# A change to a kernel

A Trainium2 kernel in raw Bass. Each change is traced through the code before it is run; then its result is given, and at the end why.

## The inputs

From the reference program:

~~~python
kernel_name = 'mk_prb_d1_jaxref_r8_94a32c'
~~~

The reference program's inputs, by name, type and shape:

~~~text
L0_attn_x: float32 [4, 1024, 128]
L0_attn_Wq: float32 [128, 128]
L0_attn_Wk: float32 [128, 64]
L0_attn_Wv: float32 [128, 64]
L0_attn_memory: float32 [64, 64]
L0_attn_memory_norm: float32 [64]
L0_attn_memory_weight: float32 [1]
L0_ffn_gw1: float32 [32, 128]
L0_ffn_gb1: float32 [32]
L0_ffn_gw2: float32 [8, 32]
L0_ffn_gb2: float32 [8]
L0_ffn_qWm: float32 [128, 128]
L0_ffn_qU: float32 [8, 128, 16]
L0_ffn_qS: float32 [8, 16]
L0_ffn_qV: float32 [8, 16, 128]
L0_ffn_qb: float32 [128]
L0_ffn_kWm: float32 [128, 128]
L0_ffn_kU: float32 [8, 128, 16]
L0_ffn_kS: float32 [8, 16]
L0_ffn_kV: float32 [8, 16, 128]
L0_ffn_kb: float32 [128]
L0_ffn_vWm: float32 [128, 128]
L0_ffn_vU: float32 [8, 128, 16]
L0_ffn_vS: float32 [8, 16]
L0_ffn_vV: float32 [8, 16, 128]
L0_ffn_vb: float32 [128]
L0_ffn_oWm: float32 [128, 128]
L0_ffn_oU: float32 [8, 128, 16]
L0_ffn_oS: float32 [8, 16]
L0_ffn_oV: float32 [8, 16, 128]
L0_ffn_ob: float32 [128]
~~~

## The kernel

This version passes the check below. Parts that the changes do not touch are left out, as marked.

~~~python
import concourse.bass as bass
from concourse import mybir
from contextlib import ExitStack
FP32 = mybir.dt.float32
BF16 = mybir.dt.bfloat16
ALU = mybir.AluOpType
ACT = mybir.ActivationFunctionType
AX = mybir.AxisListType
def attention_mix_kernel(nc, x, w_attn, w_main, u_t, v_er, s_er, b_qkv, b_o, g_w1, g_b1, g_w2, g_b2,
                         mem_aug, mem_w, ident_in, before_in, out):
    B, S, D = x.shape
    E = g_w2.shape[1]
    GH = g_w1.shape[1]
    HD = 8
    NH = D // HD
    T = S // 128
    J = 4
    HG = NH // J
    RG = 2 * HG
    RU = 2 * RG
    NG = B * RG
    NU = 2 * NG
    HQ = S // 2
    ST = HQ // 128
    GC = J * HD
    MW = D // 2 + 1
    SCALE = float(HD) ** -0.5
    EPS = 1e-5
    PARTS = 3
    KR = 6 * HD
    Q_RUNS = [(0, 3, 0), (3, 2, 0), (5, 1, 0)]
    K_RUNS = [(0, 3, 0), (3, 2, 1), (5, 1, 2)]
    LOADS = 2 * (len(Q_RUNS) + len(K_RUNS))
    SHIFTS = 8
    JOB = 16 * PARTS
    q_parts = nc.dram_tensor("q_parts", (NG, J, PARTS, HD, S), BF16, kind="Internal").ap()
    k_parts = nc.dram_tensor("k_parts", (NG, J, PARTS, HD, S), BF16, kind="Internal").ap()
    ctx = ExitStack()
    with ctx:
        def sb(name, shape, dt=FP32):
            return ctx.enter_context(nc.sbuf_tensor(name, shape, dt))
        def sem(name):
            return ctx.enter_context(nc.semaphore(name))
# ... lines 44 to 58 left out
        before = sb("before", [1, E, E])
        bn_st = sb("bn_st", [128, B * T, 6])
        bn_mv = sb("bn_mv", [128, B * T, 2])
        rstd = sb("rstd", [128, 3, B * T])
# ... lines 63 to 67 left out
        gate_h = sb("gate_h", [GH, 2 * GH])
# ... lines 69 to 91 left out
        v_now = sb("v_now", [128, 2, T, J, 32])
        exp_q = sb("exp_q", [128, 2, 2, S], BF16)
        exp_k = sb("exp_k", [128, 2, J, S], BF16)
        max_q = sb("max_q", [128, 2, J, S], BF16)
        max_k = sb("max_k", [128, 2, 2, S], BF16)
# ... lines 97 to 99 left out
        p_exp = sb("p_exp", [128, 2, J, HQ])
# ... lines 101 to 106 left out
        psum = ctx.enter_context(nc.psum_tensor("psum", [128, 8 * 512], FP32))
        def bank(n, k=1):
            return psum[:, n * 512:(n + k) * 512]
        x_first = sem("x_first")
        x_rest = sem("x_rest")
        w_first = sem("w_first")
        w_loaded = sem("w_loaded")
        init_step = sem("init_step")
        init_done = sem("init_done")
        ln_step = sem("ln_step")
        ln_done = sem("ln_done")
        ones_step = sem("ones_step")
        w_scaled = sem("w_scaled")
        pow_in = sem("pow_in")
        pow_out = sem("pow_out")
        xn_ready = sem("xn_ready")
        to_act = sem("to_act")
        act_took = sem("act_took")
# ... lines 125 to 144 left out
        first_split = sem("first_split")
        split_step = sem("split_step")
        first_stored = sem("first_stored")
        q_stored = sem("q_stored")
        k_stored = sem("k_stored")
        x_step = sem("x_step")
        max_loaded = sem("max_loaded")
        exp_loaded = sem("exp_loaded")
        shift_loaded = sem("shift_loaded")
        v_staged = sem("v_staged")
        scores_ready = sem("scores_ready")
        exp_done = sem("exp_done")
        pv_done = sem("pv_done")
        pv_evac = sem("pv_evac")
        ring_full = sem("ring_full")
        ring_free = sem("ring_free")
        maxima_turned = sem("maxima_turned")
        maxima_taken = sem("maxima_taken")
# ... lines 163 to 175 left out
        ACT_TAKES = 14
        GATE_STEPS = 12
        TAKE = {"x": 1, "q": 3, "k": 5, "v": 7}
        def take(name, part):
            return TAKE[name] + part % 2 + 6 * (part // 2)
        LEAD = T + T // 2 + 1
        FIRST, LAST = -LEAD, NU * T
        PERIOD = 4 * T
        ROW = RU * T
        LOOP_FROM = T
        ROUNDS = (LAST - LEAD - LOOP_FROM) // PERIOD
        LOOP_TO = LOOP_FROM + ROUNDS * PERIOD
        END = LAST + T // 2
        RR = ROW // PERIOD
        WORK = 2 * PERIOD
        def has_max(s):
            return 0 <= s + LEAD < LAST
        def has_scores(s):
            return 0 <= s < LAST
        def has_pv(s):
            return 0 <= s - 1 < LAST
        def has_shift(s):
            return s % T == 2 * T - LEAD and 0 <= s // T + 1 < NU
        def has_out(s):
            return s % T == 2 and 0 <= s // T - 1 < NU
        entry, entries_before, n = {}, {}, 0
        for s in range(FIRST, END):
            entries_before[s] = n
            for kind in ("max", "max2"):
                if has_max(s):
                    entry[kind, s] = n
                    n += 1
        n_entries = n
        PER_ROUND = entries_before[LOOP_FROM + PERIOD] - entries_before[LOOP_FROM]
        def pv_bank(unit):
            return bank(6 + unit % 2)
        def slot(e):
            return bank(2 + 2 * (e % 2), 2)
        def fixed(base, step):
            return base
        TENSOR = {5: ("x", 0), 6: ("x", 1), 7: ("hidden", 0), 12: ("logits", 0), 13: ("q", 0), 14: ("q", 1),
                  15: ("k", 0), 20: ("gates", 0), 21: ("k", 1), 22: ("v", 0), 23: ("v", 1), 29: ("memory", 0),
                  30: ("memory", 1), 31: ("memory", 2), 37: ("memory", 3), 38: ("weights", 0), 39: ("q", 2),
                  45: ("q", 3), 46: ("k", 2), 47: ("k", 3), 53: ("v", 2), 54: ("v", 3), 55: ("turn", 0),
                  61: ("turn", 1), 62: ("out", 0), 63: ("out", 1)}
        TENSOR_0 = {-13: ("hidden", 0), -12: ("logits", 0), -10: ("memory", 0), -9: ("memory", 1),
                    -8: ("memory", 2), -7: ("memory", 3), -5: ("gates", 0), -3: ("weights", 0), -2: ("q", 2),
                    -1: ("q", 3), 4: ("k", 2), 5: ("k", 3), 6: ("v", 2), 7: ("v", 3)}
        VECTOR = {0: [[("norm", 0)], []], 1: [[("norm", 1)], []], 4: [[("norm", 2)], [("norm", 3)]],
                  7: [[("hidden", 0)], []], 12: [[("gate", 1)], [("gate", 2)]], 13: [[("gate", 3)], [("gate", 4)]],
                  14: [[("gate", 5)], [("gate", 6)]], 15: [[("gate", 7)], [("gate", 8)]],
                  16: [[("gate", 9)], [("gate", 10)]], 17: [[("gate", 11)], [("gate", 12)]],
                  18: [[], [("gate", 13)]], 20: [[("gates", 0)], []], 21: [[("elu", 0)], []],
                  22: [[("elu", 1)], []], 23: [[("ug", 0), ("ug", 1)], [("ug", 2), ("ug", 3)]],
                  29: [[("memory", 0)], []], 30: [[("memory", 1)], []], 31: [[("memory", 2)], []],
                  37: [[("memory", 3)], []], 38: [[("weights", 0)], []], 48: [[("share", 0)], []],
                  49: [[("share", 1)], []], 51: [[("share", 2)], []], 52: [[("share", 3)], []],
                  62: [[("out", 0)], []], 63: [[("out", 1)], []]}
        VECTOR_0 = {-13: [[("hidden", 0)], []], -12: [[("gate", 1), ("elu", 0)], [("gate", 2)]],
                    -11: [[("gate", 3), ("elu", 1)], [("gate", 4)]], -10: [[("memory", 0), ("gate", 5)], [("gate", 6)]],
                    -9: [[("memory", 1), ("gate", 7)], [("gate", 8)]],
                    -8: [[("memory", 2), ("gate", 9)], [("gate", 10)]],
                    -7: [[("memory", 3), ("gate", 11)], [("gate", 12)]], -6: [[("gate", 13)], []],
                    -5: [[("gates", 0)], []], -4: [[("ug", 0), ("ug", 1), ("ug", 2), ("ug", 3)], []],
                    -3: [[("weights", 0)], []]}
        SCALAR = {13: [("gate exp", 0)], 16: [("neg", 0)], 18: [("tanh", 0)], 19: [("exp", 0)], 40: [("gather", 0)],
                  41: [("gather", 1)], 43: [("gather", 2)], 44: [("gather", 3)]}
        SCALAR_0 = {-11: [("gate exp", 0)]}
        OF_OUTPUT = ("turn", "out", "share", "gather")
        def first_row(b):
            return isinstance(b, int) and b == 0
        def wanted(work, b, o):
            return (o if work[0] in OF_OUTPUT else b) is not None
        def tensor_work(m, b, o):
            work = (TENSOR_0 if first_row(b) else TENSOR).get(m)
            return work if work and wanted(work, b, o) else None
        def stream(eng, substep, last):
            def rounds(count, index):
                with eng.Fori(0, count) as i:
                    for s in range(LOOP_FROM, LOOP_FROM + PERIOD):
                        substep(s, lambda base, step: index(i) * step + base, None, None, None)
            def work(b, o, at):
                for m in range(WORK):
                    substep(LOOP_FROM + m, at, m, b, o)
            for s in range(FIRST, LOOP_FROM):
                substep(s, fixed, s, 0, None)
            work(1, None, fixed)
            rounds(RR - 2, lambda i: i + 2)
            with eng.Fori(1, B - 1) as b:
                work(b + 1, b - 1, lambda base, step: b * (RR * step) + base)
                rounds(RR - 2, lambda i: b * RR + i + 2)
            done = (B - 1) * RR
            work(None, B - 2, lambda base, step: base + done * step)
            rounds(ROUNDS - done - 2, lambda i: i + (done + 2))
            for s in range(LOOP_TO, END):
                substep(s, fixed, None, None, None)
            last()
        def load_operand(eng, dst, slot_no, parts, group, runs, done):
            for h in range(2):
                rows = parts[group].rearrange("(p h) c d s -> h (c d) p s", h=2)[h]
                for block, count, part in runs:
                    at = 64 * h + HD * block
                    cols = slice(h, J, 2) if dst.shape[2] == J else slice(0, 2)
                    eng.dma_start(dst[at:at + HD * count, slot_no, cols, :],
                                  rows[HD * part:HD * (part + count)]).then_inc(done, 16)
        def store_parts(eng, k, b, done):
            for c, part in enumerate((part_hi[:, k, :], part_mid[:, k % 2, :], part_lo[:, k % 2, :])):
                dst, at = ((q_parts, c), (k_parts, PARTS - 1 - c))[k % 2]
                first = b * RG + (k // 2) * HG
                groups = slice(first, first + HG) if isinstance(b, int) else bass.ds(first, HG)
                eng.dma_start(dst[groups, :, at, :, :].rearrange("g j d s -> (g j) d s"), part).then_inc(done, 16)
        WEIGHTS = [(w_m[:, :, :], w_main), (u_sb[:, :, :], u_t), (v_sb[:, :, :], v_er), (s_sb[:, :], s_er),
# ... lines 288 to 292 left out
        def _(sp):
            for b in range(B):
                sp.dma_start(x_all[:, b * T:(b + 1) * T, :],
                             x[b].rearrange("(t p) d -> p t d", p=128)).then_inc(x_rest if b else x_first, 16)
            for k in range(2):
                sp.wait_ge(first_split, k + 1)
                store_parts(sp, k, 0, first_stored)
            sp.wait_ge(first_stored, 2 * JOB)
            sp.wait_ge(init_done, 7)
            for g in range(2):
                load_operand(sp, max_q, g, q_parts, g, Q_RUNS, max_loaded)
                load_operand(sp, max_k, g, k_parts, g, K_RUNS, max_loaded)
                if g == 0:
                    load_operand(sp, exp_q, 0, q_parts, 0, Q_RUNS, exp_loaded)
                    load_operand(sp, exp_k, 0, k_parts, 0, K_RUNS, exp_loaded)
            def place_shift(unit, g, at):
                sp.wait_ge(maxima_taken, at(unit + 1, 8))
                half = unit % 2
                for c, src in enumerate((shift_hi, shift_lo)):
                    for h in range(2):
                        row = 64 * h + KR + c
                        for p in range(2):
                            first = (2 * h + p) * ST
                            sp.dma_start(exp_q[row:row + 1, g % 2, p, half * HQ:(half + 1) * HQ],
                                         src[first:first + ST, half, :]).then_inc(shift_loaded, 16)
            place_shift(0, 0, fixed)
            def group(g, at):
                if g + 1 < NG:
                    sp.wait_ge(scores_ready, at(8 * T * g + 1, 32 * T))
                    load_operand(sp, exp_q, (g + 1) % 2, q_parts, at(g + 1, 4), Q_RUNS, exp_loaded)
                    load_operand(sp, exp_k, (g + 1) % 2, k_parts, at(g + 1, 4), K_RUNS, exp_loaded)
                place_shift(2 * g + 1, g, at)
                if g + 2 < NG:
                    sp.wait_ge(ring_full, at(entry["max", 2 * T * (g + 1) - LEAD] + 1, 2 * PER_ROUND))
                    if (g + 2) % HG == 0:
                        sp.wait_ge(q_stored, at(JOB * ((g + 2) // HG), JOB))
                        sp.wait_ge(k_stored, at(JOB * ((g + 2) // HG), JOB))
                    load_operand(sp, max_q, g % 2, q_parts, at(g + 2, 4), Q_RUNS, max_loaded)
                    load_operand(sp, max_k, g % 2, k_parts, at(g + 2, 4), K_RUNS, max_loaded)
                if g + 1 < NG:
                    place_shift(2 * g + 2, g + 1, at)
            group(0, fixed)
            turns = (NG - 3) // HG
            with sp.Fori(0, turns) as i:
                for g in range(1, 1 + HG):
                    group(g, lambda base, step: i * step + base)
            for g in range(1 + turns * HG, NG):
                group(g, fixed)
            for h in range(2):
                sp.wait_ge(out_summed, 2 * (B - 1) + h + 1)
                sp.dma_start(out[B - 1, h * HQ:(h + 1) * HQ].rearrange("(t p) d -> p t d", p=128),
                             mixed[:, h * ST:(h + 1) * ST, :]).then_inc(last_stored, 16)
            sp.wait_ge(last_stored, 32)
            sp.wait_ge(out_stored, 16 * (B - 1))
        @block.gpsimd
        def _(pool):
            pool.memset(half_power[:, :], -0.5).then_inc(init_step, 1)
            pool.wait_ge(init_step, 1)
            for part in (slice(0, T), slice(T, B * T)):
                pool.wait_ge(pow_in, 2 if part.start else 1)
                pool.tensor_tensor(rstd[:, 0, part], rstd[:, 1, part], half_power[:, part],
                                   ALU.pow).then_inc(pow_out, 1)
                if part.start:
                    break
                pool.memset(gate_h[:, :], 0.0).then_inc(init_done, 1)
                pool.memset(max_q[:, :, :, :].bitcast(FP32), 0.0).then_inc(init_done, 1)
                pool.memset(max_k[:, :, :, :].bitcast(FP32), 0.0).then_inc(init_done, 1)
                pool.memset(exp_q[:, :, :, :].bitcast(FP32), 0.0).then_inc(init_done, 1)
                pool.memset(v_now[:, :, :, :, :], 0.0).then_inc(init_step, 1)
                pool.wait_ge(init_step, 2)
                pool.memset(v_now[:, :, :, :, HD:HD + 1], 1.0).then_inc(init_done, 1)
            def split(k, b):
                q_or_k = (q_stored, k_stored)[k % 2]
                pool.wait_ge(hi_ready, b * 4 + (k + 1))
                pool.tensor_tensor(rest[:, :], full[:, k, :], part_hi[:, k, :], ALU.subtract)
                if isinstance(b, int) and b == 0:
                    pool.wait_ge(first_stored, 2 * JOB)
                else:
                    pool.wait_ge(q_or_k, b * (2 * JOB) + (k // 2 - 1) * JOB)
                pool.tensor_tensor(part_mid[:, k % 2, :], full[:, k, :], part_hi[:, k, :],
                                   ALU.subtract).then_inc(split_step, 1)
                n = 2 * k - 3
                pool.wait_ge(split_step, b * 8 + n)
                pool.tensor_tensor(part_lo[:, k % 2, :], rest[:, :], part_mid[:, k % 2, :],
                                   ALU.subtract).then_inc(split_step, 1)
                pool.wait_ge(split_step, b * 8 + (n + 1))
                pool.tensor_tensor(pass_on[:, 0:1], half_power[0:1, 0:1], half_power[0:1, 0:1], ALU.add)
                store_parts(pool, k, b, q_or_k)
            def add_memory(b):
                am = a_mem.rearrange("p t a c -> p t (a c)")
                pool.wait_ge(memory_taken, b * 4 + 4)
                pool.tensor_tensor(am, am, ob_row[:, :].unsqueeze(1).to_broadcast([128, T, D]),
                                   ALU.add).then_inc(x_step, 1)
                here = x_all[:, bass.ds(b * T, T), :]
                pool.wait_ge(x_step, b * 2 + 1)
                pool.wait_ge(w_loaded, 16 * len(WEIGHTS))
                pool.tensor_tensor(here, here, am, ALU.add).then_inc(x_step, 1)
            def mix(o):
                pool.wait_ge(mix_ready, o + 1)
                pool.wait_ge(x_step, o * 2 + 2)
                pool.wait_ge(w_loaded, 16 * len(WEIGHTS))
                pool.tensor_tensor(mixed[:, :, :], mixed[:, :, :], x_all[:, bass.ds(o * T, T), :],
                                   ALU.add).then_inc(x_mixed, 1)
            def store_out(o):
                pool.wait_ge(out_summed, o * 2 + 2)
                pool.tensor_tensor(pass_on[:, 1:2], half_power[0:1, 0:1], half_power[0:1, 0:1], ALU.add)
                pool.dma_start(out[o].rearrange("(t p) d -> p t d", p=128), mixed[:, :, :]).then_inc(out_stored, 16)
# ... lines 400 to 416 left out
        def _(act):
            act.dma_start(ident[:, :], ident_in).then_inc(w_first, 16)
            act.dma_start(w_a[:, :, :], w_attn).then_inc(w_first, 16)
            for dst, src in WEIGHTS:
                act.dma_start(dst, src).then_inc(w_loaded, 16)
            act.wait_ge(w_loaded, 16 * len(WEIGHTS))
            nc.scalar.activation(mw[:, 1:2], mw[:, 0:1], ACT.Exp, scale=-1.0).then_inc(gate_exp, 1)
            def empty(name, part, b, src):
                n = take(name, part)
                half = slice((part % 2) * HQ, (part % 2 + 1) * HQ)
                branch = part // 2
                if n == 3 and not first_row(b):
                    act.wait_ge(q_stored, b * (2 * JOB) - JOB)
                    act.wait_ge(k_stored, b * (2 * JOB) - JOB)
                    act.wait_ge(elu_ready, b)
                act.wait_ge(to_act, b * ACT_TAKES + n)
                if name == "x":
                    nc.scalar.activation(xnt[:, half], src, ACT.Identity,
                                         accum_out=pooled[:, part:part + 1]).then_inc(act_took, 1)
                elif name == "v":
                    tiles = slice((part % 2) * ST, (part % 2 + 1) * ST)
                    heads = v_all[:, bass.ds((b % 2) * RG + branch * HG, HG), tiles, :, :].rearrange(
                        "p g t j d -> p t g (j d)")
                    nc.scalar.activation(heads, src.rearrange("p (t g c) -> p t g c", t=ST, g=HG),
                                         ACT.Identity).then_inc(act_took, 1)
                else:
                    k = 2 * branch + (name == "k")
                    off = bias[:, k % 2:k % 2 + 1] if branch else 0.0
                    nc.scalar.activation(full[:, k, half], src, ACT.Identity, bias=off).then_inc(act_took, 1)
            def round_hi(name, part, b):
                k = 2 * (part // 2) + (name == "k")
                half = slice((part % 2) * HQ, (part % 2 + 1) * HQ)
                act.wait_ge(act_took, b * ACT_TAKES + take(name, part))
                done = nc.scalar.activation(part_hi[:, k, half], full[:, k, half], ACT.Identity)
                if part % 2:
                    done.then_inc(hi_ready, 1)
            def prepare(name, part, b, o):
                if name == "gate exp":
                    act.wait_ge(gate_step, b * GATE_STEPS + 2)
                    nc.scalar.activation(gate_e[:, :], logits[:, :], ACT.Exp,
                                         bias=gate_s[:, 0:1]).then_inc(gate_exp, 1)
                elif name == "neg":
                    act.wait_ge(act_took, b * ACT_TAKES + take("q", 1))
                    nc.scalar.activation(elu_a[:, :], full[:, 0, :], ACT.Relu, scale=-1.0).then_inc(neg_ready, 1)
                elif name == "tanh":
                    act.wait_ge(neg_ready, b + 1)
                    nc.scalar.activation(elu_t[:, :], elu_a[:, :], ACT.Tanh, scale=-0.5)
                elif name == "exp":
                    if not first_row(b):
                        act.wait_ge(x_step, b * 2)
                    nc.scalar.activation(elu_e[:, :], elu_a[:, :], ACT.Exp, scale=-1.0).then_inc(tanh_ready, 1)
                elif name == "gather":
                    gather(part, o)
# ... lines 470 to 475 left out
            def empty_turned(h, o, src):
                act.wait_ge(ct_ready, o * 2 + (h + 1))
                nc.scalar.activation(ctx_t[:, h * HQ:(h + 1) * HQ], src, ACT.Identity,
                                     bias=bias[:, 2:3]).then_inc(ct_evac, 1)
            def stage_v(g, at):
                nc.scalar.activation(v_now[:, g % 2, :, :, 0:HD], v_all[:, at(g, 2) % (2 * RG), :, :, :],
                                     ACT.Identity).then_inc(v_staged, 1)
            def last():
                o = B - 1
                act.wait_ge(elu_ready, B)
                for hg in range(HG):
                    act.wait_ge(heads_taken, o * RU + RU // 2 + 2 * hg + 2)
                    gather(hg, o)
                for h in range(2):
                    empty_turned(h, o, bank(2 + h))
            def substep(s, at, m, b, o):
                unit = s // T - 1
                work = tensor_work(m, b, o)
                for j in range(J):
                    if has_scores(s):
                        if j == 0 and s >= 2:
                            act.wait_ge(pv_done, at(s - 1, PERIOD))
                        n = J * s + j
                        act.wait_ge(scores_ready, at(n + 1, J * PERIOD))
                        nc.scalar.activation(p_exp[:, s % 2, j, :], bank(n % 2), ACT.Exp,
                                             scale=SCALE).then_inc(exp_done, 1)
                    if j == 1:
                        if s % (2 * T) == 2 and 0 <= s < LAST - 2 * T:
                            stage_v(s // (2 * T) + 1, at)
                        if work and work[0] in TAKE:
                            empty(*work, b, pv_bank(s // T + 1))
# ... lines 507 to 514 left out
                if s % T == 0 and 0 <= unit < NU:
                    act.wait_ge(pv_done, at(s, PERIOD))
                    nc.scalar.activation(pv_sb[:, unit % 2, :], bank(6 + unit % 2),
                                         ACT.Identity).then_inc(pv_evac, 1)
            for n, name in enumerate(("x", "q", "k")):
                for h in range(2):
                    empty(name, h, 0, bank(2 + 2 * n + h))
                    if n:
                        round_hi(name, h, 0)
            for name in ("neg", "tanh", "exp"):
                prepare(name, 0, 0, None)
            for h in range(2):
                empty("v", h, 0, bank(h))
            act.wait_ge(act_took, 8)
            act.wait_ge(init_done, 7)
            stage_v(0, fixed)
            stream(act, substep, last)
        @block.tensor
        def _(pe):
            def taken(name, part, b, o):
                if name in TAKE:
                    pe.wait_ge(act_took, b * ACT_TAKES + take(name, part))
                elif name == "hidden":
                    pe.wait_ge(hidden_ready, b + 1)
                elif name == "logits":
# ... lines 540 to 548 left out
                elif name == "out":
                    pe.wait_ge(out_summed, o * 2 + (part + 1))
            def prepare(name, part, b, o, dst):
                h, branch = part % 2, part // 2
                if name == "x":
# ... lines 554 to 557 left out
                elif name in ("q", "k"):
# ... lines 559 to 561 left out
                    w = (w_now if branch else w_a)[:, int(name == "k"), :]
                    nc.tensor.matmul(dst, w, xnt[:, h * HQ:(h + 1) * HQ], start=True, stop=True).then_inc(to_act, 1)
                elif name == "v":
                    w = (w_now if branch else w_a)[:, 2, :]
# ... lines 566 to 607 left out
                elif name == "out":
                    pe.wait_ge(ct_evac, o * 2 + (h + 1))
                    for t in range(ST):
                        rows = slice((h * ST + t) * 128, (h * ST + t + 1) * 128)
                        last = nc.tensor.matmul(dst[:, t * 128:(t + 1) * 128], ctx_t[:, rows], wo_all[:, o, :],
                                                start=True, stop=True)
                    last.then_inc(moe_ready, 1)
            def last():
                pe.wait_ge(ring_free, n_entries)
                for name in ("turn", "out"):
                    for h in range(2):
                        prepare(name, h, None, B - 1, bank((2 if name == "turn" else 4) + h))
            def claim(e, at):
                if e >= 2:
                    pe.wait_ge(ring_free, at(e - 1, PER_ROUND))
            def substep(s, at, m, b, o):
                unit, kt = s // T, s % T
                def before(*places):
                    for place in places:
# ... lines 627 to 646 left out
                def turn_maxima():
                    last_max = entry["max2", (unit + 2) * T - 1 - LEAD]
                    if unit >= 1:
                        pe.wait_ge(heads_taken, at(unit, 4))
                    pe.wait_ge(ring_free, at(last_max + 1, PER_ROUND))
                    nc.tensor.matmul(pv_bank(unit + 1)[0:16, 0:128], neg_max[:, (unit + 1) % 2, :], ident[:, :],
                                     start=True, stop=True).then_inc(maxima_turned, 1)
                def scores(j):
                    n = J * s + j
                    if n >= 2:
                        pe.wait_ge(exp_done, at(n - 1, J * PERIOD))
                    g, half = unit // 2, unit % 2
                    if kt == 0 and j == 0:
                        if half == 0:
                            pe.wait_ge(exp_loaded, at(16 * LOADS * (g + 1), 32 * LOADS))
                        pe.wait_ge(shift_loaded, at(16 * SHIFTS * (unit + 1), 64 * SHIFTS))
                    nc.tensor.matmul(bank(n % 2), exp_k[:, g % 2, j, kt * 128:(kt + 1) * 128],
                                     exp_q[:, g % 2, j // 2, half * HQ:(half + 1) * HQ],
                                     start=True, stop=True).then_inc(scores_ready, 1)
                def pv():
                    q = s - 1
                    u, t = q // T, q % T
                    pe.wait_ge(exp_done, at(J * s, J * PERIOD))
                    if t == 0 and before(*range(m - 2, m - 2 - T // 2, -1) if m is not None else ()):
                        taken(*before(*range(m - 2, m - 2 - T // 2, -1)), b, o)
                    if t == 0 and u % 2 == 0:
                        pe.wait_ge(v_staged, at(u // 2 + 1, 2))
                    for j in range(J):
                        last = nc.tensor.matmul(bank(6 + u % 2)[32 * j:32 * j + 32, :],
                                                v_now[:, (u // 2) % 2, t, j, :], p_exp[:, q % 2, j, :],
                                                start=(t == 0), stop=(t == T - 1))
                    last.then_inc(pv_done, 1)
                def maxima(h, kind):
                    e = entry[kind, s]
                    mu, mt = (s + LEAD) // T, (s + LEAD) % T
                    mg, half, p, t = mu // 2, mu % 2, mt // ST, mt % ST
                    claim(e, at)
                    if half == 0 and mt == 0 and kind == "max":
                        pe.wait_ge(max_loaded, at(16 * LOADS * max(mg + 1, 2), 32 * LOADS))
                    q0 = half * HQ + t * 128
                    for c in range(2):
                        mm = nc.tensor.matmul(slot(e)[:, c * HQ:(c + 1) * HQ],
                                              max_q[:, mg % 2, 2 * p + h, q0:q0 + 128],
                                              max_k[:, mg % 2, p, c * HQ:(c + 1) * HQ], start=True, stop=True)
                    mm.then_inc(ring_full, 1)
                if has_scores(s):
# ... lines 693 to 712 left out
            for n, name in enumerate(("x", "q", "k", "v")):
                for h in range(2):
                    prepare(name, h, 0, None, bank((2 + 2 * n + h) % 8))
            pe.wait_ge(act_took, 8)
            stream(pe, substep, last)
        @block.vector
        def _(dve):
            def statistics(part, k):
                for t in range(part.start, part.stop):
                    last = nc.vector.bn_stats(bn_st[:, t, :], x_all[:, t, :])
                last.then_inc(ln_step, 1)
                dve.wait_ge(ln_step, 5 * k + 1)
                for t in range(part.start, part.stop):
                    last = nc.vector.bn_aggr(bn_mv[:, t, :], bn_st[:, t, :])
                last.then_inc(ln_step, 1)
                dve.wait_ge(ln_step, 5 * k + 2)
                first, var, tmp = (rstd[:, i, part] for i in range(3))
                nc.vector.tensor_scalar(var, bn_mv[:, part, 1], EPS, None, ALU.add).then_inc(pow_in, 1)
                dve.wait_ge(pow_out, k + 1)
                nc.vector.tensor_tensor(tmp, first, first, ALU.mult).then_inc(ln_step, 1)
                dve.wait_ge(ln_step, 5 * k + 3)
                nc.vector.tensor_tensor(tmp, tmp, var, ALU.mult).then_inc(ln_step, 1)
                dve.wait_ge(ln_step, 5 * k + 4)
                nc.vector.tensor_scalar(tmp, tmp, -0.5, 1.5, ALU.mult, ALU.add).then_inc(ln_step, 1)
                dve.wait_ge(ln_step, 5 * k + 5)
                nc.vector.tensor_tensor(first, first, tmp, ALU.mult).then_inc(ln_done, 1)
                dve.wait_ge(ln_done, k + 1)
            def normalise(j, b):
                for t in (2 * j, 2 * j + 1):
                    last = nc.vector.tensor_scalar(xn[:, t, :], x_all[:, b * T + t, :], bn_mv[:, b * T + t, 0:1],
                                                   rstd[:, 0, bass.ds(b * T + t, 1)], ALU.subtract, ALU.mult)
                if j % 2:
                    last.then_inc(xn_ready, 1)
            dve.wait_ge(x_first, 16)
            statistics(slice(0, T), 0)
            for j in range(T // 2):
                normalise(j, 0)
            nc.vector.memset(exp_k[:, :, :, :].bitcast(FP32), 0.0).then_inc(ones_step, 1)
            dve.wait_ge(ones_step, 1)
            for h in range(2):
                nc.vector.memset(exp_k[64 * h + 32:64 * h + 64, :, h:J:2, :], 1.0).then_inc(init_done, 1)
            first_rest = mixed[:, :, :].rearrange("p t d -> p (t d)")
            for k in range(2):
                dve.wait_ge(hi_ready, k + 1)
                if k:
                    dve.wait_ge(first_split, 1)
                nc.vector.tensor_tensor(first_rest, full[:, k, :], part_hi[:, k, :],
                                        ALU.subtract).then_inc(first_step, 1)
                dve.wait_ge(first_step, 2 * k + 1)
                nc.vector.tensor_copy(part_mid[:, k, :], first_rest).then_inc(first_step, 1)
                dve.wait_ge(first_step, 2 * k + 2)
                nc.vector.tensor_tensor(part_lo[:, k, :], first_rest, part_mid[:, k, :],
                                        ALU.subtract).then_inc(first_split, 1)
            dve.wait_ge(x_rest, 16 * (B - 1))
            statistics(slice(T, B * T), 1)
            dve.wait_ge(w_loaded, 16 * len(WEIGHTS))
            nc.vector.tensor_scalar(gw1[:, :], gw1[:, :], 1.0 / S, None, ALU.mult).then_inc(w_scaled, 1)
            dve.wait_ge(gate_exp, 1)
            nc.vector.tensor_scalar(mw[:, 1:2], mw[:, 1:2], 1.0, None, ALU.add).then_inc(w_scaled, 1)
            dve.wait_ge(w_scaled, 2)
            nc.vector.reciprocal(mw[:, 2:3], mw[:, 1:2]).then_inc(w_scaled, 1)
            dve.wait_ge(w_scaled, 3)
            nc.vector.tensor_scalar(mw[:, 3:4], mw[:, 2:3], -1.0, 1.0, ALU.mult, ALU.add).then_inc(w_scaled, 1)
            dve.wait_ge(w_scaled, 4)
            weighted = mem_sb[:, :].rearrange("p (a c) -> p a c", a=2)[:, :, 0:MW - 1]
            nc.vector.tensor_scalar(weighted, weighted, mw[:, 2:3], None, ALU.mult).then_inc(w_scaled, 1)
            def gate(i, b):
                if i == 1:
                    dve.wait_ge(logits_full, b + 1)
# ... lines 782 to 815 left out
            def gate_bank(b):
                return (-12 if first_row(b) else LOOP_FROM + 12) // T + 1
            def prepare(name, part, b, o, src):
                if name == "norm":
                    normalise(part, b)
                elif name == "hidden":
                    if first_row(b):
                        dve.wait_ge(init_done, 7)
                    dve.wait_ge(hidden_full, b + 1)
                    nc.vector.tensor_scalar(gate_h[:, 0:1], src[0:GH, 0:1], gb1[:, 0:1], 0.0, ALU.add,
                                            ALU.max).then_inc(hidden_ready, 1)
                elif name == "gate":
                    gate(part, b)
                elif name == "gates":
                    dve.wait_ge(gates_full, b + 1)
                    nc.vector.tensor_scalar(gs[:, :], s_sb[:, :], src[:, 192:193], None,
                                            ALU.mult).then_inc(scale_taken, 1)
                elif name == "ug":
                    if part == 0:
                        dve.wait_ge(scale_taken, b + 1)
                    last = nc.vector.tensor_scalar(ug[:, part, :], u_sb[:, part, :], gs[:, part:part + 1], None,
                                                   ALU.mult)
                    if part == 3:
                        last.then_inc(ug_ready, 1)
                elif name == "elu" and part == 0:
                    dve.wait_ge(tanh_ready, b + 1)
                    nc.vector.scalar_tensor_tensor(elu_t[:, :], elu_e[:, :], 1.0, elu_t[:, :], ALU.add,
                                                   ALU.mult).then_inc(elu_step, 1)
                elif name == "elu":
                    dve.wait_ge(elu_step, b + 1)
                    nc.vector.scalar_tensor_tensor(elu_a[:, :], full[:, 0, :], 0.0, elu_t[:, :], ALU.max,
                                                   ALU.add).then_inc(elu_ready, 1)
                elif name == "memory":
                    num = src.rearrange("p (t n) -> p t n", t=2)[:, :, 0:2 * MW].rearrange(
                        "p t (a c) -> p t a c", a=2)
                    dve.wait_ge(memory_full, b * 4 + (part + 1))
                    nc.vector.reciprocal(mem_inv[:, part, :, :], num[:, :, :, MW - 1]).then_inc(memory_inv, 1)
                    dve.wait_ge(memory_inv, b * 4 + (part + 1))
                    nc.vector.tensor_tensor(a_mem[:, part * 2:(part + 1) * 2, :, :], num[:, :, :, 0:MW - 1],
                                            mem_inv[:, part, :, :].unsqueeze(3).to_broadcast([128, 2, 2, MW - 1]),
                                            ALU.mult).then_inc(memory_taken, 1)
                elif name == "weights":
                    dve.wait_ge(weights_full, b + 1)
                    nc.vector.tensor_tensor(wo_all[:, b, :], src[:, 3 * D:4 * D], w_m[:, 3, :], ALU.add)
                    nc.vector.tensor_tensor(w_now[:, :, :], src[:, 0:3 * D].rearrange("p (w o) -> p w o", w=3),
                                            w_m[:, 0:3, :], ALU.add).then_inc(weights_ready, 1)
                elif name == "share":
                    if part == 0 and not first_row(o):
                        dve.wait_ge(out_stored, o * 16)
                    last = nc.vector.tensor_scalar(
                        mixed[:, :, part * GC:(part + 1) * GC].rearrange("p (h t) c -> p h t c", h=2),
                        ctx_all[:, bass.ds((o % 2) * RU + 2 * part, 2), :, :], mw[:, 3:4], None, ALU.mult)
                    if part == HG - 1:
                        last.then_inc(mix_ready, 1)
                elif name == "out":
                    dve.wait_ge(x_mixed, o + 1)
                    dve.wait_ge(moe_ready, o * 2 + (part + 1))
                    rows = mixed[:, part * ST:(part + 1) * ST, :]
                    nc.vector.tensor_tensor(rows, src.rearrange("p (t d) -> p t d", t=ST), rows,
                                            ALU.add).then_inc(out_summed, 1)
            def last():
                for h in range(2):
                    prepare("out", h, None, B - 1, bank(4 + h))
            def substep(s, at, m, b, o):
# ... lines 880 to 889 left out
                def maximum(h, kind):
                    e = entry[kind, s]
                    mu, mt = (s + LEAD) // T, (s + LEAD) % T
                    col = 8 * h + mt
                    dve.wait_ge(ring_full, at(e + 1, PER_ROUND))
                    nc.vector.tensor_reduce(neg_max[:, mu % 2, col:col + 1], slot(e), AX.X, ALU.max,
                                            negate=True).then_inc(ring_free, 1)
                if has_out(s):
                    heads = pv_bank(unit - 1).rearrange("p (t j c) -> p t j c", t=ST, j=J)
                    dve.wait_ge(heads_turned, at(unit, 4))
                    nc.vector.reciprocal(sum_inv[:, (unit - 1) % 2, :, :], heads[:, :, :, HD]).then_inc(inv_done, 1)
                if has_max(s):
                    maximum(0, "max")
# ... lines 903 to 915 left out
                    nc.vector.tensor_copy(shift_hi[:, (unit + 1) % 2, :], turned).then_inc(hi_done, 1)
                    dve.wait_ge(hi_done, at(unit + 2, 4))
                    nc.vector.tensor_tensor(shift_lo[:, (unit + 1) % 2, :], turned, shift_hi[:, (unit + 1) % 2, :],
                                            ALU.subtract).then_inc(maxima_taken, 1)
                if has_max(s):
                    maximum(1, "max2")
            stream(dve, substep, last)
def kernel(**inputs):
    import numpy as np
    import concourse.bacc as bacc
    from concourse.bass_utils import run_bass_kernel_spmd as run
    a = {k.replace("L0_", ""): np.ascontiguousarray(v) for k, v in inputs.items()}
    ws = ("q", "k", "v", "o")
    E, D, R = a["ffn_qU"].shape
    kv = a["attn_Wk"].shape[1]
    hd = 8
    def twice(w):
        return np.repeat(w.reshape(D, kv // hd, hd), 2, axis=1).reshape(D, D)
    mem = np.zeros((D, 2 * (kv + 1)), np.float32)
    for i in range(2):
        mem[i * kv:(i + 1) * kv, i * (kv + 1):i * (kv + 1) + kv] = a["attn_memory"]
        mem[i * kv:(i + 1) * kv, i * (kv + 1) + kv] = a["attn_memory_norm"]
    arrays = {
        "x": a["attn_x"],
        "w_attn": np.stack([a["attn_Wq"], twice(a["attn_Wk"]), twice(a["attn_Wv"])], axis=1),
        "w_main": np.stack([a[f"ffn_{w}Wm"].T for w in ws], axis=1),
        "u_t": np.stack([a[f"ffn_{w}U"].transpose(0, 2, 1).reshape(E * R, D) for w in ws], axis=1),
        "v_er": np.stack([a[f"ffn_{w}V"].reshape(E * R, D) for w in ws], axis=1),
        "s_er": np.stack([a[f"ffn_{w}S"].reshape(E * R) for w in ws], axis=1),
        "b_qkv": np.stack([a[f"ffn_{w}b"] for w in ("q", "k", "v")], axis=1),
        "b_o": a["ffn_ob"],
        "g_w1": a["ffn_gw1"].T,
        "g_b1": a["ffn_gb1"].reshape(-1, 1),
        "g_w2": a["ffn_gw2"].T,
        "g_b2": a["ffn_gb2"].reshape(1, E),
        "mem_aug": mem,
        "mem_w": a["attn_memory_weight"],
        "ident_in": np.eye(128, dtype=np.float32),
        "before_in": np.tri(E, k=-1, dtype=np.float32).reshape(1, E, E),
    }
    nc = bacc.Bacc("TRN2", target_bir_lowering=False, num_devices=1)
    maps, args = {}, []
    for name, v in arrays.items():
        v = np.ascontiguousarray(v)
        maps[f"in_{name}"] = v
        args.append(nc.dram_tensor(f"in_{name}", v.shape, mybir.dt.from_np(v.dtype), kind="ExternalInput").ap())
    out = nc.dram_tensor("out_0", a["attn_x"].shape, mybir.dt.float32, kind="ExternalOutput").ap()
    attention_mix_kernel(nc, *args, out)
    r = run(nc, [maps], core_ids=[0])
    return r.results[0]["out_0"]
~~~

## The check

Each version is built for the chip and then run in the instruction-level simulator with its race detector on. The run must end, and the outputs must be finite and agree with the reference within bounds. A version can fail by a data race, a semaphore race, a deadlock, NaN or inf, wrong values, a read of memory that it has not written, or a refusal by the build. The simulator fills memory that was never written with NaN and refuses most reads of bytes that still belong to an earlier tile.

## Change 1, to the kernel above

~~~diff
--- before.py
+++ after.py
@@ -27,6 +27,7 @@
     SCALE = float(HD) ** -0.5
     EPS = 1e-5
     PARTS = 3
+    TWO_ONES = 1.0 + 0x3F80 / 2 ** 23
     KR = 6 * HD
     Q_RUNS = [(0, 3, 0), (3, 2, 0), (5, 1, 0)]
     K_RUNS = [(0, 3, 0), (3, 2, 1), (5, 1, 2)]
@@ -113,9 +114,9 @@
         w_loaded = sem("w_loaded")
         init_step = sem("init_step")
         init_done = sem("init_done")
+        exp_init = sem("exp_init")
         ln_step = sem("ln_step")
         ln_done = sem("ln_done")
-        ones_step = sem("ones_step")
         w_scaled = sem("w_scaled")
         pow_in = sem("pow_in")
         pow_out = sem("pow_out")
@@ -148,7 +149,7 @@
         q_stored = sem("q_stored")
         k_stored = sem("k_stored")
         x_step = sem("x_step")
-        max_loaded = sem("max_loaded")
+        max_loaded = [sem("max_loaded_even"), sem("max_loaded_odd")]
         exp_loaded = sem("exp_loaded")
         shift_loaded = sem("shift_loaded")
         v_staged = sem("v_staged")
@@ -211,6 +212,12 @@
             return bank(6 + unit % 2)
         def slot(e):
             return bank(2 + 2 * (e % 2), 2)
+        FREE = (LAST - LEAD + 1) * J
+        score_bank, emptied_by, last_use = {}, {}, {}
+        for n in range(LAST * J):
+            score_bank[n] = n % 2 if n < FREE else (n - FREE) % 6
+            emptied_by[n] = last_use.get(score_bank[n], -1) + 1
+            last_use[score_bank[n]] = n
         def fixed(base, step):
             return base
         TENSOR = {5: ("x", 0), 6: ("x", 1), 7: ("hidden", 0), 12: ("logits", 0), 13: ("q", 0), 14: ("q", 1),
@@ -231,8 +238,8 @@
                   37: [[("memory", 3)], []], 38: [[("weights", 0)], []], 48: [[("share", 0)], []],
                   49: [[("share", 1)], []], 51: [[("share", 2)], []], 52: [[("share", 3)], []],
                   62: [[("out", 0)], []], 63: [[("out", 1)], []]}
-        VECTOR_0 = {-13: [[("hidden", 0)], []], -12: [[("gate", 1), ("elu", 0)], [("gate", 2)]],
-                    -11: [[("gate", 3), ("elu", 1)], [("gate", 4)]], -10: [[("memory", 0), ("gate", 5)], [("gate", 6)]],
+        VECTOR_0 = {-13: [[("hidden", 0)], []], -12: [[("gate", 1)], [("gate", 2)]],
+                    -11: [[("gate", 3)], [("gate", 4)]], -10: [[("memory", 0), ("gate", 5)], [("gate", 6)]],
                     -9: [[("memory", 1), ("gate", 7)], [("gate", 8)]],
                     -8: [[("memory", 2), ("gate", 9)], [("gate", 10)]],
                     -7: [[("memory", 3), ("gate", 11)], [("gate", 12)]], -6: [[("gate", 13)], []],
@@ -298,11 +305,12 @@
                 sp.wait_ge(first_split, k + 1)
                 store_parts(sp, k, 0, first_stored)
             sp.wait_ge(first_stored, 2 * JOB)
-            sp.wait_ge(init_done, 7)
+            sp.wait_ge(init_done, 3)
             for g in range(2):
-                load_operand(sp, max_q, g, q_parts, g, Q_RUNS, max_loaded)
-                load_operand(sp, max_k, g, k_parts, g, K_RUNS, max_loaded)
+                load_operand(sp, max_q, g, q_parts, g, Q_RUNS, max_loaded[g])
+                load_operand(sp, max_k, g, k_parts, g, K_RUNS, max_loaded[g])
                 if g == 0:
+                    sp.wait_ge(exp_init, 3)
                     load_operand(sp, exp_q, 0, q_parts, 0, Q_RUNS, exp_loaded)
                     load_operand(sp, exp_k, 0, k_parts, 0, K_RUNS, exp_loaded)
             def place_shift(unit, g, at):
@@ -327,8 +335,8 @@
                     if (g + 2) % HG == 0:
                         sp.wait_ge(q_stored, at(JOB * ((g + 2) // HG), JOB))
                         sp.wait_ge(k_stored, at(JOB * ((g + 2) // HG), JOB))
-                    load_operand(sp, max_q, g % 2, q_parts, at(g + 2, 4), Q_RUNS, max_loaded)
-                    load_operand(sp, max_k, g % 2, k_parts, at(g + 2, 4), K_RUNS, max_loaded)
+                    load_operand(sp, max_q, g % 2, q_parts, at(g + 2, 4), Q_RUNS, max_loaded[g % 2])
+                    load_operand(sp, max_k, g % 2, k_parts, at(g + 2, 4), K_RUNS, max_loaded[g % 2])
                 if g + 1 < NG:
                     place_shift(2 * g + 2, g + 1, at)
             group(0, fixed)
@@ -348,19 +356,24 @@
         def _(pool):
             pool.memset(half_power[:, :], -0.5).then_inc(init_step, 1)
             pool.wait_ge(init_step, 1)
-            for part in (slice(0, T), slice(T, B * T)):
-                pool.wait_ge(pow_in, 2 if part.start else 1)
+            def first_root(part, k):
+                pool.wait_ge(pow_in, k + 1)
                 pool.tensor_tensor(rstd[:, 0, part], rstd[:, 1, part], half_power[:, part],
                                    ALU.pow).then_inc(pow_out, 1)
-                if part.start:
-                    break
-                pool.memset(gate_h[:, :], 0.0).then_inc(init_done, 1)
-                pool.memset(max_q[:, :, :, :].bitcast(FP32), 0.0).then_inc(init_done, 1)
-                pool.memset(max_k[:, :, :, :].bitcast(FP32), 0.0).then_inc(init_done, 1)
-                pool.memset(exp_q[:, :, :, :].bitcast(FP32), 0.0).then_inc(init_done, 1)
-                pool.memset(v_now[:, :, :, :, :], 0.0).then_inc(init_step, 1)
-                pool.wait_ge(init_step, 2)
-                pool.memset(v_now[:, :, :, :, HD:HD + 1], 1.0).then_inc(init_done, 1)
+            first_root(slice(0, T), 0)
+            pool.memset(gate_h[:, :], 0.0).then_inc(init_done, 1)
+            pool.memset(max_q[:, :, :, :].bitcast(FP32), 0.0).then_inc(init_done, 1)
+            pool.memset(max_k[:, :, :, :].bitcast(FP32), 0.0).then_inc(init_done, 1)
+            pool.memset(v_now[:, :, :, :, :], 0.0).then_inc(init_step, 1)
+            pool.wait_ge(init_step, 2)
+            pool.memset(v_now[:, :, :, :, HD:HD + 1], 1.0).then_inc(init_done, 1)
+            pool.memset(exp_q[:, :, :, :].bitcast(FP32), 0.0).then_inc(exp_init, 1)
+            pool.memset(exp_k[:, :, :, :].bitcast(FP32), 0.0).then_inc(init_step, 1)
+            pool.wait_ge(init_step, 3)
+            for h in range(2):
+                pool.memset(exp_k[64 * h + 32:64 * h + 64, :, h:J:2, :].bitcast(FP32),
+                            TWO_ONES).then_inc(exp_init, 1)
+            first_root(slice(T, B * T), 1)
             def split(k, b):
                 q_or_k = (q_stored, k_stored)[k % 2]
                 pool.wait_ge(hi_ready, b * 4 + (k + 1))
@@ -497,7 +510,7 @@
                             act.wait_ge(pv_done, at(s - 1, PERIOD))
                         n = J * s + j
                         act.wait_ge(scores_ready, at(n + 1, J * PERIOD))
-                        nc.scalar.activation(p_exp[:, s % 2, j, :], bank(n % 2), ACT.Exp,
+                        nc.scalar.activation(p_exp[:, s % 2, j, :], bank(score_bank[n]), ACT.Exp,
                                              scale=SCALE).then_inc(exp_done, 1)
                     if j == 1:
                         if s % (2 * T) == 2 and 0 <= s < LAST - 2 * T:
@@ -526,7 +539,7 @@
             for h in range(2):
                 empty("v", h, 0, bank(h))
             act.wait_ge(act_took, 8)
-            act.wait_ge(init_done, 7)
+            act.wait_ge(init_done, 4)
             stage_v(0, fixed)
             stream(act, substep, last)
         @block.tensor
@@ -613,7 +626,7 @@
                                                 start=True, stop=True)
                     last.then_inc(moe_ready, 1)
             def last():
-                pe.wait_ge(ring_free, n_entries)
+                pe.wait_ge(exp_done, LAST * J)
                 for name in ("turn", "out"):
                     for h in range(2):
                         prepare(name, h, None, B - 1, bank((2 if name == "turn" else 4) + h))
@@ -653,14 +666,16 @@
                                      start=True, stop=True).then_inc(maxima_turned, 1)
                 def scores(j):
                     n = J * s + j
-                    if n >= 2:
-                        pe.wait_ge(exp_done, at(n - 1, J * PERIOD))
+                    if emptied_by[n]:
+                        pe.wait_ge(exp_done, at(emptied_by[n], J * PERIOD))
+                    elif score_bank[n] >= 2:
+                        pe.wait_ge(ring_free, n_entries)
                     g, half = unit // 2, unit % 2
                     if kt == 0 and j == 0:
                         if half == 0:
                             pe.wait_ge(exp_loaded, at(16 * LOADS * (g + 1), 32 * LOADS))
                         pe.wait_ge(shift_loaded, at(16 * SHIFTS * (unit + 1), 64 * SHIFTS))
-                    nc.tensor.matmul(bank(n % 2), exp_k[:, g % 2, j, kt * 128:(kt + 1) * 128],
+                    nc.tensor.matmul(bank(score_bank[n]), exp_k[:, g % 2, j, kt * 128:(kt + 1) * 128],
                                      exp_q[:, g % 2, j // 2, half * HQ:(half + 1) * HQ],
                                      start=True, stop=True).then_inc(scores_ready, 1)
                 def pv():
@@ -682,7 +697,7 @@
                     mg, half, p, t = mu // 2, mu % 2, mt // ST, mt % ST
                     claim(e, at)
                     if half == 0 and mt == 0 and kind == "max":
-                        pe.wait_ge(max_loaded, at(16 * LOADS * max(mg + 1, 2), 32 * LOADS))
+                        pe.wait_ge(max_loaded[mg % 2], at(16 * LOADS * (mg // 2 + 1), 16 * LOADS))
                     q0 = half * HQ + t * 128
                     for c in range(2):
                         mm = nc.tensor.matmul(slot(e)[:, c * HQ:(c + 1) * HQ],
@@ -717,7 +732,7 @@
             stream(pe, substep, last)
         @block.vector
         def _(dve):
-            def statistics(part, k):
+            def variance(part, k):
                 for t in range(part.start, part.stop):
                     last = nc.vector.bn_stats(bn_st[:, t, :], x_all[:, t, :])
                 last.then_inc(ln_step, 1)
@@ -726,8 +741,9 @@
                     last = nc.vector.bn_aggr(bn_mv[:, t, :], bn_st[:, t, :])
                 last.then_inc(ln_step, 1)
                 dve.wait_ge(ln_step, 5 * k + 2)
+                nc.vector.tensor_scalar(rstd[:, 1, part], bn_mv[:, part, 1], EPS, None, ALU.add).then_inc(pow_in, 1)
+            def inverse_root(part, k):
                 first, var, tmp = (rstd[:, i, part] for i in range(3))
-                nc.vector.tensor_scalar(var, bn_mv[:, part, 1], EPS, None, ALU.add).then_inc(pow_in, 1)
                 dve.wait_ge(pow_out, k + 1)
                 nc.vector.tensor_tensor(tmp, first, first, ALU.mult).then_inc(ln_step, 1)
                 dve.wait_ge(ln_step, 5 * k + 3)
@@ -744,13 +760,10 @@
                 if j % 2:
                     last.then_inc(xn_ready, 1)
             dve.wait_ge(x_first, 16)
-            statistics(slice(0, T), 0)
+            variance(slice(0, T), 0)
+            inverse_root(slice(0, T), 0)
             for j in range(T // 2):
                 normalise(j, 0)
-            nc.vector.memset(exp_k[:, :, :, :].bitcast(FP32), 0.0).then_inc(ones_step, 1)
-            dve.wait_ge(ones_step, 1)
-            for h in range(2):
-                nc.vector.memset(exp_k[64 * h + 32:64 * h + 64, :, h:J:2, :], 1.0).then_inc(init_done, 1)
             first_rest = mixed[:, :, :].rearrange("p t d -> p (t d)")
             for k in range(2):
                 dve.wait_ge(hi_ready, k + 1)
@@ -764,7 +777,7 @@
                 nc.vector.tensor_tensor(part_lo[:, k, :], first_rest, part_mid[:, k, :],
                                         ALU.subtract).then_inc(first_split, 1)
             dve.wait_ge(x_rest, 16 * (B - 1))
-            statistics(slice(T, B * T), 1)
+            variance(slice(T, B * T), 1)
             dve.wait_ge(w_loaded, 16 * len(WEIGHTS))
             nc.vector.tensor_scalar(gw1[:, :], gw1[:, :], 1.0 / S, None, ALU.mult).then_inc(w_scaled, 1)
             dve.wait_ge(gate_exp, 1)
@@ -820,7 +833,7 @@
                     normalise(part, b)
                 elif name == "hidden":
                     if first_row(b):
-                        dve.wait_ge(init_done, 7)
+                        dve.wait_ge(init_done, 4)
                     dve.wait_ge(hidden_full, b + 1)
                     nc.vector.tensor_scalar(gate_h[:, 0:1], src[0:GH, 0:1], gb1[:, 0:1], 0.0, ALU.add,
                                             ALU.max).then_inc(hidden_ready, 1)
@@ -919,6 +932,9 @@
                                             ALU.subtract).then_inc(maxima_taken, 1)
                 if has_max(s):
                     maximum(1, "max2")
+            prepare("elu", 0, 0, None, None)
+            prepare("elu", 1, 0, None, None)
+            inverse_root(slice(T, B * T), 1)
             stream(dve, substep, last)
 def kernel(**inputs):
     import numpy as np
~~~

### Trace

1. Hunks, in order.
- `TWO_ONES`: new fp32 constant.
- Semaphores: `exp_init` added, `ones_step` removed, `max_loaded` split into even and odd.
- `score_bank`, `emptied_by`: score matmuls from `n = FREE` on rotate over PSUM banks 0 to 5.
- `VECTOR_0`: `("elu", 0)` and `("elu", 1)` leave the first row's schedule.
- SP: `init_done` 7 becomes 3; `exp_init` 3 stands before the `exp_q`/`exp_k` loads; max loads increment by parity.
- Pool: `first_root`; memsets reordered; the `exp_k` memsets move here; `exp_q` and the ones count on `exp_init`.
- ACT: reads `bank(score_bank[n])`; `init_done` 4.
- PE: `last` waits on `exp_done`; `scores` waits by `emptied_by` or `ring_free`; `maxima` waits by parity.
- DVE: `statistics` split into `variance` and `inverse_root`; memsets removed; `init_done` 4; elu and the second `inverse_root` come before `stream`.

2. Sizes. The DMA into `HQ` columns and `bank` of 512 fit HQ = 512, S = 1024, T = 8, ST = 4. With D = 128: NH = 16, HG = 4, RU = 16, LEAD = 13, PERIOD = 32, ROW = 128, RR = 4, WORK = 64. The table keys -13 and 63 agree. LAST = 128·B.

3. Increments of `init_done` after the change, all from Pool, in issue order: `gate_h` (1st), `max_q` (2nd), `max_k` (3rd), the `v_now` ones (4th). The total is 4. ACT and DVE wait for 4, the full count, so `stage_v(0)` and the write of `gate_h[:, 0:1]` follow all four memsets. DVE reaches `pow_in` 1 before any wait on Pool's later work, so the count is reached.

4. SP's `sp.wait_ge(init_done, 3)` is a partial count. Does 3 mean that `max_q` and `max_k` are zeroed? The fourth increment stands behind `pool.wait_ge(init_step, 2)`, met by the `v_now` zero memset issued after `max_k`. The Trainium skill, GPSIMD Engine Reference, states that an instruction completes when all eight cores have finished, that each core's writes count once landed, and that a core starts instruction N+1 when its share of N is finished. Every core takes the `v_now` memsets, both over 128 partitions, after its share of `max_k`. All four increments come from one engine, and the fourth cannot replace the third: for it to fire, each core has already passed `max_k`. Value 3 is therefore the first three memsets, and the loads into `max_q`, `max_k` follow them.

5. `exp_init`: `exp_q` zero (1), two ones memsets (2). SP waits for 3, the full count, before `load_operand(sp, exp_q, 0, ...)`. `place_shift(0, 0, fixed)` and the slot 1 loads follow on SP after that wait. The zero fill of `exp_k` and the ones overlap; `pool.wait_ge(init_step, 3)` orders them: `half_power` 1, `v_now` 2, `exp_k` 3, each waited before the next is issued. PE reads `exp_k` only after `exp_loaded`.

6. The ones operand. `exp_k[64*h+32:64*h+64, :, h:J:2, :].bitcast(FP32)` has a contiguous last dimension of 1024 bf16, 512 words, rows 2048 bytes apart, start partitions 32 and 96, all in SBUF. `TWO_ONES` = 1 + 16256/2^23 has exponent field 0x7F and mantissa 0x003F80: bits 0x3F803F80, exact in fp32, two bf16 ones. The loads then overwrite rows up to 64h+47; rows KR = 48 and 49 keep 1.0, as before.

7. `max_loaded` parity. One group gives LOADS = 12 DMAs, 192. PE waits on `max_loaded[mg % 2]` for 192·(mg//2+1): mg 0 even 192, mg 1 odd 192, mg 2 even 384. A round holds 4 units, 2 groups, one per parity, so step 192 is right. Python parity in loops: the PE round spans 2 groups, the SP round HG = 4 groups, both even. Can group 2's loads fill group 0's count? They wait for `ring_full` at `entry["max", 16-13]+1`, the first matmul pair of mg 1, which PE issues after passing its wait on even 192. The counts do not mix.

8. `score_bank` inside loops. FREE = 4·(LAST−12), so s ≥ LAST−12. ROUNDS = (128B−21)//32 = 4B−1, LOOP_TO = LAST−24. The loop bodies use small s, with bank n%2 and `emptied_by[n]` = n−1, the old value; n = 0, 1 give 0 with bank below 2, no wait. The last `rounds` count is 4B−1−4(B−1)−2 = 1, based at s in 8..39, far below FREE. The six-bank rotation runs only in the fixed tail.

9. Tail by hand, F = FREE (even). n = F takes bank 0, last used by F−2: waits `exp_done` F−1. n = F+1, bank 1, waits F. n = F+2..F+5 take banks 2 to 5, first use: `pe.wait_ge(ring_free, n_entries)`. The last maxima run at s = LAST−14 (`s + LEAD < LAST`); DVE's reduce of every entry increments `ring_free` without needing later PE work, and the wait is the full count, so slots in banks 2 to 5 are read out. n = F+6, bank 0, waits F+1, the exp of n = F. The last, F+47, takes bank 5 and waits F+42. ACT uses the same table, after `scores_ready` n+1.

10. Who else uses banks 2 to 5 in the tail? `m` is None there, so no prepared work; `turn_maxima` and `pv` use banks 6 and 7. PE's `last` writes banks 2 to 5 after `exp_done` = LAST·J, every exp finished, and the earlier `ring_free` wait still covers the maxima. Does a longer PE lead hurt `p_exp` or `exp_q`? `p_exp[:, s % 2]` is guarded by `pv_done` on ACT, and `pv` by `exp_done`; no operand load depends on the removed tight wait, since `scores_ready` counts are unchanged.

11. DVE split. `ln_step` for k = 1: 6, 7 in `variance`, 8, 9, 10 in `inverse_root`, with no other increments between. `var` is written before `pow_in`, and `pow_out` k+1 follows it. `rstd[:, 0]` for later rows is read by `normalise` in `stream`, after `dve.wait_ge(ln_done, 2)`. Pool's second `first_root` needs `pow_in` 2, given after `x_rest` and the first split, which depends on `hi_ready` from ACT only. No cycle with Pool forms.

12. Moved elu. `("elu", 0)` waits `tanh_ready` 1, which ACT raises in its prologue after `neg_ready`; `act_took` for q is raised by ACT when it empties the q matmuls of PE's prologue, which need `xn_ready`, the weights and ACT's `act_took` for x. ACT is FIFO, and `elu_t` is written by the tanh before the exp that increments. `("elu", 1)` waits `elu_step` 1, reads `full[:, 0, :]`, and raises `elu_ready` earlier than before, which only loosens its waiters. DVE's earlier waits (`gate_exp` 1, `w_loaded`) are met at ACT's start. The bodies of `gate`, `gather`, parts of `prepare` and `substep` are left out.

13. Removed DVE block: it took `ones_step` and two `init_done` increments; all three waiters on 7 were recounted in steps 3 and 4. No space grows.

14. Weighing. No certain fault appears. The partial wait `init_done` 3 is the most exposed semaphore use, held by per-core order on Pool. The riskiest new access is the score matmul into banks 2 to 5, closed by `pe.wait_ge(ring_free, n_entries)` and, for `last`, by `pe.wait_ge(exp_done, LAST * J)`. The version is expected to pass.

Verdict before the run: it passes the check (chance of passing: 72 in 100).

### Result

The version failed with a data race.

~~~text
RaceCondition: Serialization hazard (Pool instruction with Q7 core 0 writing SBUF partitions 32-47 then Pool instruction with Q7 core 2 writing SBUF partitions 32-47): the earlier instruction is Pool instruction #15 and engine Pool is only synchronized with Pool instructions through #14 when the current instruction issues; two Q7 cores both reading, or both writing, the same 16 SBUF partitions at the same time can corrupt data and hang the Pool engine (seen on trn2 hardware). Make the Pool engine wait for the earlier instruction's completion before it issues the current one.
Earlier instruction:
I-620 :  PL Memset wait:S[init_step]>=3 out=[dt.float32@exp_k_set+131072:[[4096, 32], [1024, 4], [1, 512]]] mode=Const constant=1065369472  update:S[exp_init]++1
Current instruction:
I-623 :  PL TensorTensor wait:S[pow_in]>=2 out=[dt.float32@rstd_set+8:[[96, 128], [1, 24]]] in=[dt.float32@rstd_set+40:[[96, 128], [1, 24]], dt.float32@half_power_set+8:[[32, 128], [1, 24]]] op=AluOpType.pow  update:S[pow_out]++1
~~~

## Trying a fix

The earlier line, I-620, is the ones memset for h = 0: offset 131072 at 4096 words per partition is start partition 32. Cores are counted from there, so core 0 writes partitions 32-47. The current line, I-623, is the second `first_root`, over 128 partitions from 0, where core 2 writes 32-47. Its only wait is `pow_in` >= 2, raised by DVE. Pool's last wait on its own work, `init_step` 3, covers the `exp_k` zero fill (#14), not the ones memset (#15). Change 1 moved these memsets onto Pool in front of `first_root(slice(T, B * T), 1)`. The h = 1 memset has the same slip: core 0 writes 96-111, core 6 later. Pool must wait for `exp_init` 3, the full count, which covers both memsets before any later Pool work.

~~~diff
--- before.py
+++ after.py
@@ -374,4 +374,5 @@
                 pool.memset(exp_k[64 * h + 32:64 * h + 64, :, h:J:2, :].bitcast(FP32),
                             TWO_ONES).then_inc(exp_init, 1)
+            pool.wait_ge(exp_init, 3)
             first_root(slice(T, B * T), 1)
             def split(k, b):
~~~

`exp_init` receives one increment from `exp_q` and two from the ones memsets, all issued by Pool before the new wait, so 3 is reachable and final and no deadlock can form. Both offset memsets have then completed before `first_root` and all later Pool work. They write disjoint partitions, so they need no wait between them. What remains is a fault hidden behind this one, in the partial `init_done` 3, the score banks of the tail or left-out lines. Chance of passing: 86 in 100.

The patched version passed the check.

The run confirms the cause: `pool.wait_ge(exp_init, 3)` before the second `first_root` clears the race, and the full count is reached without deadlock. The wait cures the fault by ordering both ones memsets before any later Pool work. It gives up only the overlap of those memsets with the second `pow`. The h = 1 memset was never reported on its own, so its share rests on the code; the patched version was not run on a chip.

## Why change 1 failed

The rule comes from the message: two Q7 cores must not both read, or both write, the same 16 partitions at once. Here both write them, although the tensors differ. The Trainium skill, GPSIMD Engine Reference, agrees that consecutive Pool instructions are no barrier between cores. In the kernel before the change these memsets ran on DVE, and every printed Pool write before the second `pow` starts at partition 0. On the chip, the message says, the overlap can corrupt data and hang the Pool engine.

The trace in hindsight. Step 6 visited the faulty memsets, noted "start partitions 32 and 96", and closed on address legality and the constant. Its "rows 2048 bytes apart" is also wrong, though harmless: `h:J:2` takes every second row, so the step is 4096 bytes. It did not look at the next Pool instruction. Step 5 ordered the ones after the zero fill and before SP's loads, but not before `first_root(slice(T, B * T), 1)`; step 11 tested that call only for a cycle. The unchecked assumption was that Pool instructions on different tensors need no wait between them.

Step 4 had cited the page that warns about unordered cores and used it only in favour of a pass.

The other counts (192, LAST−24, F+42) recount correctly, and the patched version keeps those lines. Step 14 ranked the wrong access as riskiest.

To carry over. When an instruction moves onto Pool, compare its start partition with those of the Pool instructions before and after it. Where different cores would both read, or both write, the same 16 partitions, even in different tensors, check that Pool waits for the earlier instruction's completion before it issues the later one. A wait on another engine's semaphore, such as `pow_in` here, does not count unless that increment itself follows the completion.
